# A change to a kernel

A Trainium2 kernel in raw Bass. Each change is traced through the code before it is run; then its result is given, and at the end why.

## The inputs

From the reference program:

~~~python
kernel_name = 'mk_gnn_preln_d2_gnn_r8_460af6'
~~~

The reference program's inputs, by name, type and shape:

~~~text
x: float32 [1250, 512]
src: int32 [21250]
dst: int32 [21250]
node_vec1: float32 [1250, 1]
L0_gnn_f_w1: float32 [64, 16]
L0_gnn_f_b1: float32 [16]
L0_gnn_f_w2: float32 [16, 16]
L0_gnn_f_b2: float32 [16]
L0_gnn_s1_w: float32 [4, 16, 512]
L0_gnn_s1_b: float32 [4, 512]
L0_gnn_b1_w: float32 [4, 16, 512]
L0_gnn_b1_b: float32 [4, 512]
L0_gnn_wq: float32 [4, 512, 512]
L0_gnn_bq: float32 [4, 512]
L0_gnn_wk: float32 [4, 512, 512]
L0_gnn_bk: float32 [4, 512]
L0_gnn_wv: float32 [4, 512, 512]
L0_gnn_bv: float32 [4, 512]
L0_gnn_wo: float32 [4, 512, 512]
L0_gnn_bo: float32 [4, 512]
L0_gnn_s2_w: float32 [4, 16, 512]
L0_gnn_s2_b: float32 [4, 512]
L0_gnn_b2_w: float32 [4, 16, 512]
L0_gnn_b2_b: float32 [4, 512]
L0_gnn_m_w1: float32 [4, 512, 512]
L0_gnn_m_b1: float32 [4, 512]
L0_gnn_m_w2: float32 [4, 512, 512]
L0_gnn_m_b2: float32 [4, 512]
L1_gnn_W1: float32 [512, 512]
L1_gnn_b1: float32 [512]
L1_gnn_W2: float32 [512, 512]
L1_gnn_b2: float32 [512]
~~~

## The kernel

This version passes the check below. Parts that the changes do not touch are left out, as marked.

~~~python
from contextlib import ExitStack
import concourse.bass as bass
from concourse import mybir
ALU = mybir.AluOpType
ACT = mybir.ActivationFunctionType
F32 = mybir.dt.float32
F32R = mybir.dt.float32r
F16 = mybir.dt.float16
BF16 = mybir.dt.bfloat16
I32 = mybir.dt.int32
AX_X = mybir.AxisListType.X
N = 1250
D = 512
E = 21250
# ... lines 15 to 17 left out
C = 16
NFREQ = 32
T = 125
NT = N // T
# ... lines 22 to 24 left out
EC = E // T
TRIO = 3
ECP = EC + TRIO
# ... lines 28 to 39 left out
AHEAD_OF = "sb y yT yTp zC v_e ct ct_t ct_e ttr Te zB k_e Tp q_st qg wa vt".split()
LOW_ROWS = 112
def build(nc, x, src, dst, node_vec1, f_w1, f_b1, f_w2, f_b2, s1_w, s1_b, b1_w, b1_b, wq, bq, wk, bk, wv, bv,
# ... lines 43 to 46 left out
    with ExitStack() as ctx:
# ... lines 48 to 101 left out
        condc = sb("condc", [KC, W], F32R)
        ident = sb("ident", [128, 128])
        cols = sb("cols", [128, 3 * L * KD + KD])
        eps = sb("eps", [T, 1])
        ln_at = sb("ln_at", [T, 1])
        big = sb("big", [T, 1])
        stats = sb("stats", [T, 2, 6])
        mv = sb("mv", [T, 2, 2])
        lnv = sb("lnv", [T, 2])
        r0 = sb("r0", [T, 2])
        nt_a = sb("nt_a", [T, 2])
        nt_b = sb("nt_b", [T, 2])
        nt_c = sb("nt_c", [T, 2])
        rstd = sb("rstd", [T, 2])
        r_zt = region(2 * 4 * D)
        ztmp = place("ztmp", [T, 2, D], F32, r_zt)
        outTl = place("outTl", [128, KD, W], F32R, r_zt)
        nmx = sb("nmx", [T, 2])
        den = sb("den", [T, 2])
        dmx = sb("dmx", [T, 2])
        rden = sb("rden", [T, 2])
        deg = sb("deg", [T, NT])
        dis = sb("dis", [T, NT])
        dis0 = sb("dis0", [T, NT])
        dis_a = sb("dis_a", [T, NT])
        dis_b = sb("dis_b", [T, NT])
        def packer(start, end):
            cur = [start]
            def pack(name, shape, dt=F32):
                here = cur[0]
                n = 1
                for k in shape[1:]:
                    n *= k
                cur[0] += (n * (2 if dt in (F16, BF16) else 4) + 31) // 32 * 32
                assert cur[0] <= end + 31, (name, cur[0] - start)
                return place(name, shape, dt, here)
            return pack
        kv_end = r_kv + 2 * 4 * (KD * N + NT * D)
        late = packer(r_kv, r_kv + 4 * KD * D)
        disb = late("disb", [128, N])
        ones = late("ones", [T, 128])
        behind_w1 = packer(r_kv + 4 * KD * D, r_kv + 4 * 3 * KD * D)
        behind_h = packer(r_kv + 4 * 8 * KD * D, kv_end)
        in_wmS = packer(r_kv + 4 * 3 * KD * D, r_kv + 4 * 8 * KD * D)
        counts = [place_in(f"counts{t}", [T, N]) for t, place_in in
                  enumerate([behind_w1] * 3 + [behind_h] * 3 + [in_wmS] * 4)]
        aggT = in_wmS("aggT", [128, KD, N])
        yT2 = place("yT2", [128, 2, KD, W], F32R, r_kv + 4 * 7 * KD * D)
        hs = place("hs", [T, NT, D], F32, r_wm)
        W2 = place("W2", [128, KD, D], F32, r_pt + 2 * 4 * KD * D)
        xs = place("xs", [T, 8, D], F32, r_pt + 3 * 4 * KD * D)
        late2 = packer(r_pt + 5 * 4 * KD * D, r_bt + 2 * 4 * N)
        diags = late2("diags", [T, N])
        early = packer(r_kv, kv_end)
        early2 = packer(r_bt, r_bt + 2 * 4 * N)
        embT = early2("embT", [2 * NFREQ, N])
        h1T = early("h1T", [C, N])
        oh_src = early("oh_src", [T, 2 * TRIO, N], BF16)
        oh_dst = early("oh_dst", [T, 2 * TRIO, T + 1], BF16)
        iota16 = early("iota16", [T, N], F16)
        iota_i = early("iota_i", [T, N], I32)
        zeros16 = early("zeros16", [T, D], BF16)
        edge_i = early("edge_i", [128, 4, T], I32)
        edge_f = early("edge_f", [128, 4, T])
        edgeT = early("edgeT", [T, 2, ECP])
        nb = early("nb", [2 * NFREQ, N])
        ph = early("ph", [2 * NFREQ, N])
        phr = early("phr", [2 * NFREQ, N])
        condT = early("condT", [C + 1, N])
        blocks = packer(kv_end - 4 * (4 * N + 24), kv_end)
        cblk = [blocks(f"cblk{i}", [T, NT, T]) for i in range(2)]
        ct = [blocks(f"ct{i}", [T, N])[:, :] for i in range(2)]
        in_wm = packer(r_wm, r_wm + 4 * 3 * KD * D)
        c_rows = [in_wm(f"c_rows{i}", [T, N]) for i in range(2)]
        b_rows = [in_wm(f"b_rows{i}", [T, N]) for i in range(2)]
        early3 = packer(r_qg, r_qg + 2 * 4 * KD * W)
        stats_all = early3("stats_all", [T, NT, 6])
        mv_all = early3("mv_all", [T, NT, 2])
        fw1 = early("fw1", [2 * NFREQ, C])
        fw2 = early("fw2", [C, C])
        fb = early("fb", [C, 2])
        freq_i = early("freq_i", [2 * NFREQ, 1], I32)
        freq = early("freq", [2 * NFREQ, 1])
        offs = early("offs", [2 * NFREQ, 1])
        brow = early("brow", [3 * L * KD + KD, 128])
        low_i = early("low_i", [128, NT + 1], I32)
        low = early("low", [128, NT + 1])
        mm_ = early("mm_", [128, 2, 6])
        cand = early("cand", [128, 2, 2 * NT])
        rel = early("rel", [128, 2, 2 * NT])
        red = early("red", [2 * NT, 1])
        rtab = early("rtab", [1, 6 * NT])
        tab = early("tab", [1, 3 * NT], I32)
        tab0 = early("tab0", [1, NT], I32)
        ps = ctx.enter_context(nc.psum_tensor("ps", [128, 8, 512], F32))
        psf = ps[:, :, :].rearrange("p b n -> p (b n)")
        ACC = (0, 1536)
        ps_S = psf[0:T, 0:N]
        ps_sb = ps[0:T, 0:4, :].rearrange("p (u a) n -> p u a n", u=2)
        ps_T = ps[:, 3:6, :]
        ps_yT = ps[:, 4:6, :]
        ps_q = ps[:, 6:8, :]
        CONSTS = 16
# ... lines 205 to 211 stand in the diff
                     "lnz zb zm S ttr exp dmx rden P Tp Te PV oT wo_mm zB st0 st1 qg qgh q_st q_ld khi vt vhi Thi wa_hi wa wm_hi wmS yThi hhi hraw ldG "
                     "h_mm h_e o_mm zC ldB "
                     "g_cnt g_cnt2 g_x zx g_nb g_A g_dg g_diag g_bc g_disb g_hs_mm g_hs g_ag g_agd g_agT g_ft g_fin g_fz g_out z0 settled").split():
            s[name] = sem(name)
        block = ctx.enter_context(nc.Block())
        def rows(ap2):
            return ((0, LOW_ROWS), (LOW_ROWS, T))
        def settled(eng):
            eng.sem_inc(s["settled"], 1)
        @block.sync
        def _(sp):
            def move(to, of, name):
                for a, b in ((0, LOW_ROWS), (LOW_ROWS, T)):
                    sp.dma_start(to[a:b], of[a:b]).then_inc(s[name], 16)
            sp.dma_start(edge_i[0:128, 0, :], src[0:128 * T].rearrange("(j p) -> j p", p=T)).then_inc(s["edge_ld"], 16)
            sp.dma_start(edge_i[0:EC - 128, 1, :], src[128 * T:E].rearrange("(j p) -> j p", p=T)).then_inc(s["edge_ld"], 16)
            sp.dma_start(edge_i[0:128, 2, :], dst[0:128 * T].rearrange("(j p) -> j p", p=T)).then_inc(s["edge_ld"], 16)
            sp.dma_start(edge_i[0:EC - 128, 3, :], dst[128 * T:E].rearrange("(j p) -> j p", p=T)).then_inc(s["edge_ld"], 16)
            sp.dma_start(nb[:, :], node_vec1.rearrange("n a -> a n").to_broadcast([2 * NFREQ, N])).then_inc(s["small_ld"], 16)
            sp.dma_start(fw1[:, :], f_w1).then_inc(s["small_ld"], 16)
            sp.dma_start(fw2[:, :], f_w2).then_inc(s["small_ld"], 16)
            sp.dma_start(fb[:, 0:1], f_b1.rearrange("(c a) -> c a", a=1)).then_inc(s["small_ld"], 16)
            sp.dma_start(fb[:, 1:2], f_b2.rearrange("(c a) -> c a", a=1)).then_inc(s["small_ld"], 16)
            for i, b in enumerate((bq, bk, m_b1)):
                sp.dma_start(brow[i * L * KD:(i + 1) * L * KD, :], b.rearrange("l (k p) -> (l k) p", p=128)).then_inc(s["brow_ld"], 16)
            sp.dma_start(brow[3 * L * KD:3 * L * KD + KD, :], g_b1.rearrange("(k p) -> k p", p=128)).then_inc(s["brow_ld"], 16)
            for t in range(NT):
                move(z[:, t, :], x[t * T:(t + 1) * T, :], "x_ld")
            def load_w(slot, w, name):
                sp.dma_start(slot, w.rearrange("(k p) n -> p k n", p=128)).then_inc(s[name], 16)
            def lay(w, l):
                return w[bass.ds(l, 1)].rearrange("a k n -> (a k) n") if not isinstance(l, int) else w[l]
            def row(b, l):
                return b[bass.ds(l, 1), :] if not isinstance(l, int) else b[l:l + 1, :]
            def load_attn(l, to):
                load_w(to[:, 0], lay(wv, l), "ldA")
                load_w(to[:, 1], lay(wk, l), "ldA")
                load_w(to[:, 2], lay(wq, l), "ldA")
                sp.dma_start(bvb[:, :], row(bv, l).to_broadcast([T, D])).then_inc(s["ldA"], 16)
            def load_ln(l, sw, sbias, bw, bbias):
                for q in (0, 32, 64):
                    sp.dma_start(lnw[q:q + C, 0, :], lay(sw, l)).then_inc(s["ldLN"], 16)
                    sp.dma_start(lnw[q + C:q + C + 1, 0, :], row(sbias, l)).then_inc(s["ldLN"], 16)
                    sp.dma_start(lnw[q:q + C, 1, :], lay(bw, l)).then_inc(s["ldLN"], 16)
                    sp.dma_start(lnw[q + C:q + C + 1, 1, :], row(bbias, l)).then_inc(s["ldLN"], 16)
            def load_o(l):
                load_w(WO, lay(wo, l), "ldO")
            def load_m(l):
                load_w(wm[:, 2], lay(m_w1, l), "ldM")
            def load_output_biases(l):
                sp.wait_ge(s["v_mm"], 2 * NC * (l + 1))
                sp.dma_start(bob[:, :], row(bo, l).to_broadcast([T, D])).then_inc(s["ldB"], 16)
                sp.dma_start(b2b[:, :], row(m_b2, l).to_broadcast([T, D])).then_inc(s["ldB"], 16)
            def load_bias(g, u):
                for a, b in ((0, LOW_ROWS), (LOW_ROWS, T)):
                    start = g * W + u * T + a
                    view = bias_dram[bass.ds(start, b - a), :] if not isinstance(g, int) else bias_dram[start:start + b - a, :]
                    sp.dma_start(bt[a:b, u, :], view).then_inc(s[f"st{u}"], 16)
            def q_view(c):
                return q_dram[c] if isinstance(c, int) else q_dram[bass.ds(c, 1)].rearrange("a p n -> (a p) n")
# ... lines 272 to 276 left out
            for t in range(NT):
                sp.wait_ge(s["ct_e"], AHEAD + 3 * (t + 1))
# ... lines 279 to 294 left out
            def layer(l, last, first=False):
                for i, c in enumerate(PROJECTED[:-1]):
                    sp.wait_ge(s["q_e"], KD * (l * NC + i + 1))
                    sp.dma_start(q_view(c), qc_flat).then_inc(s["q_st"], 16)
                    if first:
# ... lines 300 to 302 left out
                if first:
                    for i in range(2):
                        sp.wait_ge(s[f"bst_out{i}"], 32)
                settled(sp)
# ... lines 307 to 309 left out
                settled(sp)
                load_output_biases(l)
                if first:
# ... lines 313 to 315 left out
                        sp.wait_ge(s[f"bst_out{i}"], NT * 16)
                    load_o(l)
                    load_m(l)
                with sp.Fori(0, NC - 1) as g:
                    G = l * NC + g
                    sp.wait_ge(s["qg"], AHEAD + H * (G + 1))
                    sp.dma_start(qc_flat, q_view(g + 1)).then_inc(s["q_ld"], 16)
                    for u in range(2):
                        sp.wait_ge(s["ttr"], AHEAD + (UNITS * G + UNITS - 1 + u))
                        load_bias(g + 1, u)
                sp.wait_ge(s["lnz"], l + 1)
                settled(sp)
                load_ln(l, s2_w, s2_b, b2_w, b2_b)
                sp.wait_ge(s["ttr"], AHEAD + UNITS * NC * (l + 1))
                settled(sp)
                load_w(m2r[:, :, :], lay(m_w2, l), "ldM2")
                sp.wait_ge(s["lnS"], 2 * l + 2)
                settled(sp)
                if not last:
                    load_ln(l + 1, s1_w, s1_b, b1_w, b1_b)
                sp.wait_ge(s["PV"], H * NC * (l + 1))
                settled(sp)
                if not last:
                    load_attn(l + 1, wa_raw)
                else:
                    load_w(wa_raw[:, 0], g_W1, "ldA")
                    sp.dma_start(bvb[:, :], g_b2.rearrange("(a n) -> a n", a=1).to_broadcast([T, D])).then_inc(s["ldA"], 16)
                    load_x(range(8))
                sp.wait_ge(s["zB"], AHEAD + (2 * NC * (l + 1)))
                settled(sp)
                if not last:
                    load_o(l + 1)
                else:
                    load_x(range(8, NT))
                    load_w(W2[:, :, :], g_W2, "ldG")
                    for t in range(6):
                        move(counts[t], counts_dram[t * T:(t + 1) * T, :], "g_cnt")
                if not last:
                    sp.wait_ge(s["zC"], AHEAD + (2 * NC * (l + 1)))
                    load_m(l + 1)
            layer(0, False, True)
            for l in range(1, L - 1):
                layer(l, False)
            layer(L - 1, True)
            sp.wait_ge(s["o_mm"], 2 * NC * L)
            for t in range(6, NT):
                move(counts[t], counts_dram[t * T:(t + 1) * T, :], "g_cnt2")
            for t in range(NT):
                sp.wait_ge(s["g_fz"], t + 1)
                move(out[t * T:(t + 1) * T, :], z[:, t, :], "g_out")
            sp.wait_ge(s["g_out"], 32 * NT)
        @block.gpsimd
        def _(pool):
            g = nc.gpsimd
            for name in AHEAD_OF:
                pool.sem_inc(s[name], AHEAD)
            for ring in range(2):
                pool.sem_inc(s[f"oh_used{ring}"], TRIO)
            g.memset(ident[:, :], 0.0).then_inc(s["ident"], 1)
            pool.wait_ge(s["ident"], 1)
            g.affine_select(out=ident[:, :], in_=ident[:, :], compare_op=ALU.not_equal, fill=1.0, base=0,
                            pattern=[[-1, 128]], channel_multiplier=1).then_inc(s["ident"], 1)
            g.iota(iota_i[:, :], pattern=[[1, N]], base=0, channel_multiplier=0).then_inc(s["consts"], 1)
            pool.wait_ge(s["consts"], 1)
            g.iota(low_i[:, 0:NT], pattern=[[T, NT]], base=0, channel_multiplier=0).then_inc(s["consts"], 1)
            pool.wait_ge(s["consts"], 2)
            g.iota(low_i[:, NT:NT + 1], pattern=[[0, 1]], base=0, channel_multiplier=1).then_inc(s["consts"], 1)
            pool.wait_ge(s["consts"], 3)
            g.iota(freq_i[0:NFREQ, :], pattern=[[0, 1]], base=1, channel_multiplier=1).then_inc(s["consts"], 1)
            pool.wait_ge(s["consts"], 4)
            g.iota(freq_i[NFREQ:2 * NFREQ, :], pattern=[[0, 1]], base=1, channel_multiplier=1).then_inc(s["consts"], 1)
            pool.wait_ge(s["consts"], 5)
            g.memset(offs[0:NFREQ, :], 0.0).then_inc(s["consts"], 1)
            pool.wait_ge(s["consts"], 6)
            g.memset(offs[NFREQ:2 * NFREQ, :], 0.25).then_inc(s["consts"], 1)
            pool.wait_ge(s["consts"], 7)
            g.memset(edgeT[:, :, EC:ECP], -1.0).then_inc(s["consts"], 1)
            pool.wait_ge(s["consts"], 8)
            g.memset(zeros16[:, :], 0.0).then_inc(s["consts"], 1)
            pool.wait_ge(s["consts"], 9)
            g.memset(eps[:, :], EPS).then_inc(s["consts"], 1)
            pool.wait_ge(s["consts"], 10)
            g.memset(ln_at[:, :], LN_AT).then_inc(s["consts"], 1)
            pool.wait_ge(s["consts"], 11)
            g.memset(big[:, :], BIG).then_inc(s["consts"], 1)
            pool.wait_ge(s["consts"], 12)
            g.memset(condT[:, :], 1.0).then_inc(s["consts"], 1)
            pool.wait_ge(s["consts"], 13)
            g.memset(lnw[:, :, :], 0.0).then_inc(s["consts"], 1)
            pool.wait_ge(s["consts"], 14)
            g.memset(condS[:, :].bitcast(F32), 0.0).then_inc(s["consts"], 1)
# ... lines 407 to 412 stand in the diff
                settled(pool)
                g.tensor_copy(lnS[:, :, :], lnw[:, :, :]).then_inc(s["lnhi"], 1)
                pool.wait_ge(s["lnhi"], i + 1)
                settled(pool)
                q = slice(32, 32 + C + 1)
                g.tensor_tensor(lnS[q, :, :], lnw[q, :, :], lnS[q, :, :].bitcast(F32), ALU.subtract).then_inc(s["lnS"], 1)
                pool.wait_ge(s["lnS"], i + 1)
                settled(pool)
            def cond_chunk(f, c):
# ... lines 422 to 429 stand in the diff
                if isinstance(g_, int) and g_ == 0:
                    pool.wait_ge(s["q_e"], KD * NC * l + KD * (NC - 1) + h + 1)
                else:
                    pool.wait_ge(s["q_ld"], 16 * ((NC - 1) * l + g_))
                settled(pool)
                g.tensor_copy(qg[:, 0, h, :], qc[:, h, :]).then_inc(s["qgh"], 1)
                pool.wait_ge(s["qgh"], H * G + h + 1)
                settled(pool)
                g.tensor_tensor(qg[:, 1, h, :], qc[:, h, :], qg[:, 0, h, :].bitcast(F32), ALU.subtract).then_inc(s["qg"], 1)
            def v_split(l, n, us=range(2)):
                for u in us:
                    i = 2 * (l * NC + n) + u
                    pool.wait_ge(s["vt"], AHEAD + i + 1)
                    settled(pool)
                    vh, vl = (V[:, a, 2 * PROJECTED[n] + u, :] for a in range(2))
                    g.tensor_copy(vh, ztmp[:, u, :]).then_inc(s["vhi"], 1)
                    pool.wait_ge(s["vhi"], i + 1)
                    g.tensor_tensor(vl, ztmp[:, u, :], vh.bitcast(F32), ALU.subtract).then_inc(s["v_e"], 1)
            def attn_bias(l, g_):
                pool.wait_ge(s["ldB"], 32 * (l + 1))
                pool.wait_ge(s["xn"], 2 * NC * l + NC)
                settled(pool)
                for u in range(2):
                    i = 2 * g_ + u
                    z_i = z[:, i, :] if isinstance(i, int) else z[:, bass.ds(i, 1), :].rearrange("p a d -> p (a d)")
                    g.tensor_tensor(z_i, z_i, bob[:, :], ALU.add).then_inc(s["zb"], 1)
            def split_wo(l):
                pool.wait_ge(s["ldO"], 16 * (l + 1))
                settled(pool)
                for k in range(KD):
                    e = g.tensor_copy(WOS[:, 1, k], WO[:, k])
                e.then_inc(s["woh"], 1)
                pool.wait_ge(s["woh"], l + 1)
                settled(pool)
                for k in range(KD):
                    e = g.tensor_tensor(WOS[:, 0, k], WO[:, k], WOS[:, 1, k].bitcast(F32), ALU.subtract)
                e.then_inc(s["woS"], 1)
            def mlp_bias(l, c):
                pool.wait_ge(s["ldB"], 32 * (l + 1))
                pool.wait_ge(s["xn"], 2 * NC * l + NC + c + 1)
                settled(pool)
                for i in (2 * c, 2 * c + 1):
                    g.tensor_tensor(z[:, i, :], z[:, i, :], b2b[:, :], ALU.add).then_inc(s["zm"], 1)
            def add_x(c):
                pool.wait_ge(s["g_x"], 32 * NT)
                pool.wait_ge(s["zC"], AHEAD + 2 * NC * (L - 1) + 2 * (c + 1))
                settled(pool)
                for i in (2 * c, 2 * c + 1):
                    g.tensor_tensor(z[:, i, :], z[:, i, :], xs[:, i, :] if i < 8 else ztmp[:, i - 8, :], ALU.add).then_inc(s["zx"], 1)
            def h_low(l, c, js):
                for j in js:
                    pool.wait_ge(s["hraw"], KD * (l * NC + c) + j + 1)
                    settled(pool)
                    g.tensor_tensor(hT[:, 1, j, :], qc[:, j, :], hT[:, 0, j, :].bitcast(F32), ALU.subtract).then_inc(s["h_e"], 1)
            def layer(l, last):
# ... lines 485 to 496 left out
                with pool.Fori(1, NC - 1) as g_:
# ... lines 498 to 504 left out
                settled(pool)
                g.memset(lnw[:, :, :], 0.0).then_inc(s["lnz"], 1)
                split_ln(2 * l + 1)
# ... lines 508 to 510 left out
                for c in range(NC):
# ... lines 512 to 515 left out
                    if c + 2 == NC and not last:
                        split_ln(2 * l + 2)
# ... lines 518 to 530 left out
        def _(act):
# ... lines 532 to 535 left out
            def h1_out(i):
# ... lines 537 to 539 left out
                sc.activation(h1T[:, a:b], ps[0:C, 7, 0:b - a], ACT.Silu, bias=fb[:, 0:1]).then_inc(s["h1"], 1)
            def cond_out(i):
                a, b = COLS[i]
                act.wait_ge(s["cond_mm"], i + 1)
                sc.activation(condT[0:C, a:b], ps[0:C, 7, 0:b - a], ACT.Identity, bias=fb[:, 1:2]).then_inc(s["condT"], 1)
            def count_out(t):
                act.wait_ge(s["ct_mm"], t + 1)
                if t >= 2:
                    act.wait_ge(s["ct_t"], AHEAD + 3 * (t - 1))
                sc.activation(ct[t % 2], psf[0:T, ACC[t % 2]:ACC[t % 2] + N], ACT.Copy, accum_out=deg[:, t:t + 1]).then_inc(s["ct"], 1)
            def blocks_out(t):
                if t >= 2:
                    act.wait_ge(s[f"cnt_out{t % 2}"], 32 * (t // 2))
                for p, (a, b) in enumerate(PIECES):
                    act.wait_ge(s["ct_t"], AHEAD + (t * 3 + p + 1))
                    sc.activation(cblk[t % 2][:, a:b, :], ps_q[0:T, p % 2, 0:(b - a) * T].rearrange("p (t n) -> p t n", n=T),
                                  ACT.Copy).then_inc(s["ct_e"], 1)
# ... lines 557 to 610 left out
            def q_out(l, n):
                act.wait_ge(s["q_st"], AHEAD + 16 * (l * (NC - 1) + n))
                act.wait_ge(s["qg"], AHEAD + H * NC * l)
                for j in range(KD):
                    if j % 2 == 0:
                        act.wait_ge(s["q_mm"], KD * (l * NC + n) + j + 2)
                        settled(act)
                    sc.activation(qc[:, j, :], ps_q[:, j // 2, (j % 2) * W:(j % 2 + 1) * W], ACT.Identity,
                                  bias=cols[:, bass.ds(l * KD + j, 1)], scale=SCALE).then_inc(s["q_e"], 1)
            def k_out(l, n):
                c = PROJECTED[n]
                for j in range(KD):
                    if j % 2 == 0:
                        act.wait_ge(s["k_mm"], KD * (l * NC + n) + j + 2)
                        settled(act)
                    sc.activation(kT[:, 0, j, c * W:(c + 1) * W], ps_yT[:, j // 2, (j % 2) * W:(j % 2 + 1) * W], ACT.Identity,
                                  bias=cols[:, bass.ds(l * KD + (L * KD + j), 1)]).then_inc(s["khi"], 1)
            def h_out(l, c):
                for j in range(KD):
                    if j % 2 == 0:
                        act.wait_ge(s["h_mm"], KD * (l * NC + c) + j + 2)
                        settled(act)
                    for o, name in ((hT[:, 0, j, :], "hhi"), (qc[:, j, :], "hraw")):
                        sc.activation(o, ps_q[:, j // 2, (j % 2) * W:(j % 2 + 1) * W], ACT.Relu,
                                      bias=cols[:, bass.ds(2 * L * KD + l * KD + j, 1)]).then_inc(s[name], 1)
# ... lines 636 to 695 left out
            def layer(l, last, first=False):
                f = 2 * NC * l
                act.wait_ge(s["zm"], 2 * NC * l)
                for n in range(NC - 1):
# ... lines 700 to 705 left out
                    if first:
# ... lines 707 to 711 left out
                if first:
# ... lines 713 to 715 left out
                with act.Fori(0, NC - 1) as g_:
# ... lines 717 to 764 left out
        def _(dve):
            v = nc.vector
            dve.wait_ge(s["edge_ld"], 16 * 4)
            for i, r in ((0, 128), (1, EC - 128), (2, 128), (3, EC - 128)):
# ... lines 769 to 771 left out
            v.tensor_copy(low[:, :], low_i[:, :]).then_inc(s["prefix"], 1)
            v.tensor_scalar(freq[:, :], freq_i[:, :], 1.0 / 16, None, ALU.mult).then_inc(s["prefix"], 1)
            v.tensor_copy(iota16[:, :], iota_i[:, :]).then_inc(s["prefix"], 1)
            dve.wait_ge(s["prefix"], 2)
            dve.wait_ge(s["edge_f"], 1)
            for hf, r in ((0, 128), (1, EC - 128)):
                v.tensor_reduce(mm_[0:r, hf, 0:1], edge_f[0:r, 2 + hf, :], AX_X, ALU.max)
                v.tensor_reduce(mm_[0:r, hf, 1:2], edge_f[0:r, 2 + hf, :], AX_X, ALU.min)
                v.tensor_scalar(mm_[0:r, hf, 4:5], low[0:r, NT:NT + 1], -1.0, float(ECP - 128 * hf), ALU.mult, ALU.add)
                e = v.tensor_scalar(mm_[0:r, hf, 5:6], low[0:r, NT:NT + 1], float(1 + 128 * hf), None, ALU.add)
            e.then_inc(s["rm"], 1)
            dve.wait_ge(s["rm"], 1)
            for hf, r in ((0, 128), (1, EC - 128)):
                v.tensor_scalar(mm_[0:r, hf, 2:3], mm_[0:r, hf, 1:2], float(-T), None, ALU.add)
                e = v.tensor_scalar(rel[0:r, hf, NT:2 * NT], low[0:r, 0:NT], mm_[0:r, hf, 0:1], None, ALU.is_le)
            e.then_inc(s["rel"], 1)
            dve.wait_ge(s["rel"], 1)
            for hf, r in ((0, 128), (1, EC - 128)):
                e = v.scalar_tensor_tensor(out=rel[0:r, hf, 0:NT], in0=low[0:r, 0:NT], scalar=mm_[0:r, hf, 2:3],
                                           in1=rel[0:r, hf, NT:2 * NT], op0=ALU.is_gt, op1=ALU.mult)
            e.then_inc(s["rel"], 1)
            dve.wait_ge(s["rel"], 2)
            for hf, r in ((0, 128), (1, EC - 128)):
                v.tensor_scalar(cand[0:r, hf, 0:NT], rel[0:r, hf, 0:NT], mm_[0:r, hf, 4:5], None, ALU.mult)
                e = v.tensor_scalar(cand[0:r, hf, NT:2 * NT], rel[0:r, hf, 0:NT], mm_[0:r, hf, 5:6], None, ALU.mult)
            e.then_inc(s["cand"], 1)
            dve.wait_ge(s["edge_t"], 1)
            v.tensor_copy(edgeT[:, :, 0:EC], ps[0:T, 7, 0:2 * EC].rearrange("p (a e) -> p a e", a=2)).then_inc(s["edgeT"], 1)
            dve.wait_ge(s["cand_t"], 1)
            v.tensor_reduce(red[:, :], ps[0:2 * NT, 5, 0:EC], AX_X, ALU.max).then_inc(s["red"], 1)
            dve.wait_ge(s["red_t"], 1)
            n_tab = [0]
            def tab_step(ins):
                n_tab[0] += 1
                ins.then_inc(s["tab"], 1)
                dve.wait_ge(s["tab"], n_tab[0])
            R = [rtab[:, i * NT:(i + 1) * NT] for i in range(6)]
            tab_step(v.tensor_copy(rtab[:, 0:2 * NT], ps[0:1, 5, 256:256 + 2 * NT]))
            tab_step(v.tensor_tensor(R[3], R[0], R[1], ALU.add))
            tab_step(v.tensor_scalar(R[4], R[3], float(-ECP), 1.0, ALU.add, ALU.max))
            tab_step(v.tensor_scalar(R[2], R[0], -1.0, float(ECP), ALU.mult, ALU.add))
            tab_step(v.tensor_scalar(tab[:, 0:NT], R[2], float(ECP - TRIO), None, ALU.min))
            tab_step(v.tensor_scalar(R[1], R[4], 1.0 / TRIO, 1.0 / TRIO, ALU.mult, ALU.add))
            tab_step(v.tensor_scalar(R[5], R[1], MAGIC, -MAGIC, ALU.add, ALU.add))
            tab_step(v.tensor_copy(tab[:, NT:2 * NT], R[5]))
            tab_step(v.memset(rtab[:, 0:2], 0.0))
            for t in range(2, NT, 2):
                tab_step(v.tensor_tensor(rtab[:, t:t + 2], rtab[:, t - 2:t], R[5][:, t - 2:t], ALU.add))
            v.tensor_copy(tab[:, 2 * NT:3 * NT], R[0]).then_inc(s["tabi"], 1)
            dve.wait_ge(s["tabi"], 1)
            dve.wait_ge(s["edgeT"], 1)
            dve.wait_ge(s["prefix"], 3)
            def one_hots(t):
                ring = t % 2
                first = dve.value_load(tab[0:1, t:t + 1], min_val=0, max_val=ECP - TRIO)
                trios = dve.value_load(tab[0:1, NT + t:NT + t + 1], min_val=1, max_val=EC // TRIO + 1)
                before = 0 if t < 2 else dve.value_load(tab[0:1, 2 * NT + t:2 * NT + t + 1], min_val=0, max_val=(EC // TRIO + 1) * NT)
                with dve.Fori(0, trios) as i:
                    used = dve.snap((before + i) * TRIO)
                    chunk0 = dve.snap((first + i * TRIO).with_bounds(min_val=0, max_val=ECP - TRIO))
# ... lines 832 to 839 stand in the diff
                dve.wait_ge(s["small_ld"], 16 * 5)
                v.tensor_scalar(ph[:, :], nb[:, :], freq[:, 0:1], offs[:, 0:1], ALU.mult, ALU.add).then_inc(s["emb_u"], 1)
                dve.wait_ge(s["emb_u"], 1)
                v.tensor_scalar(phr[:, :], ph[:, :], MAGIC, -MAGIC, ALU.add, ALU.add).then_inc(s["emb_r"], 1)
                dve.wait_ge(s["emb_r"], 1)
                v.tensor_tensor(phr[:, :], ph[:, :], phr[:, :], ALU.subtract).then_inc(s["emb_f"], 1)
            def columns():
                dve.wait_ge(s["brow_t"], 1)
                v.tensor_scalar(cols[:, 0:L * KD], ps[:, 6, 0:L * KD], SCALE, None, ALU.mult)
                v.tensor_copy(cols[:, L * KD:], ps[:, 6, L * KD:3 * L * KD + KD]).then_inc(s["cols"], 1)
            def node_stats(tiles):
                dve.wait_ge(s["x_ld"], 32 * NT)
                for t in tiles:
                    e = v.bn_stats(stats_all[:, t, :], z[:, t, :])
                if tiles[-1] == NT - 1:
                    e.then_inc(s["i_st"], 1)
            def node_aggregate():
                dve.wait_ge(s["i_st"], 1)
                for t in range(NT):
                    e = v.bn_aggr(mv_all[:, t, :], stats_all[:, t, :])
                e.then_inc(s["i_st"], 1)
            def node_rstd():
                dve.wait_ge(s["i_st"], 4)
                v.scalar_tensor_tensor(out=dis_a[:, :], in0=mv_all[:, :, 1], scalar=EPS, in1=dis0[:, :], op0=ALU.add,
                                       op1=ALU.mult).then_inc(s["i_st"], 1)
                dve.wait_ge(s["i_st"], 5)
                v.tensor_tensor(dis_b[:, :], dis_a[:, :], dis0[:, :], ALU.mult).then_inc(s["i_st"], 1)
                dve.wait_ge(s["i_st"], 6)
                v.tensor_scalar(dis_a[:, :], dis_b[:, :], -0.5, 1.5, ALU.mult, ALU.add).then_inc(s["i_st"], 1)
                dve.wait_ge(s["i_st"], 7)
                v.tensor_tensor(dis[:, :], dis_a[:, :], dis0[:, :], ALU.mult).then_inc(s["i_st"], 1)
                dve.wait_ge(s["i_st"], 8)
                v.scalar_tensor_tensor(out=dis_b[:, :], in0=mv_all[:, :, 0], scalar=-1.0, in1=dis[:, :], op0=ALU.mult,
                                       op1=ALU.mult).then_inc(s["i_st"], 1)
            def split_wa_lo(i):
                dve.wait_ge(s["wa_hi"], 3 - i)
                v.tensor_tensor(wa[:, i, 1], wm[:, i], wa[:, i, 0].bitcast(F32), ALU.subtract).then_inc(s["wa"], 1)
            def edge_bias(i):
                dve.wait_ge(s["bln"], i + 1)
                dve.wait_ge(s["bmask"], i + 1)
                v.tensor_tensor(b_rows[i % 2][:, :], b_rows[i % 2][:, :], c_rows[i % 2][:, :], ALU.subtract).then_inc(s["bdone"], 1)
            def cond_split():
                dve.wait_ge(s["consts"], CONSTS)
                dve.wait_ge(s["condT"], 3)
                v.tensor_copy(condS[0:C + 1, :], condT[:, :])
                v.tensor_copy(condS[32:32 + C + 1, :], condT[:, :]).then_inc(s["condS0"], 1)
                dve.wait_ge(s["condS0"], 1)
                v.tensor_tensor(condS[64:64 + C + 1, :], condT[:, :], condS[0:C + 1, :].bitcast(F32), ALU.subtract).then_inc(s["condS"], 1)
            def front_stats(f, c):
                for u in range(2):
                    e = v.bn_stats(stats[:, u, :], tile_of(c, u))
                e.then_inc(s["bn"], 1)
                dve.wait_ge(s["bn"], f + 1)
                settled(dve)
                for u in range(2):
                    e = v.bn_aggr(mv[:, u, :], stats[:, u, :])
                e.then_inc(s["stats"], 1)
            def tile_of(c, u):
                i = 2 * c + u
                return z[:, i, :] if isinstance(i, int) else z[:, bass.ds(i, 1), :].rearrange("p a d -> p (a d)")
# ... lines 900 to 943 left out
            def k_out(l, n):
                c = PROJECTED[n]
                for j in range(KD):
                    if j % 2 == 0:
                        dve.wait_ge(s["khi"], KD * (l * NC + n) + j + 2)
                        settled(dve)
                    v.scalar_tensor_tensor(out=kT[:, 1, j, c * W:(c + 1) * W], in0=ps_yT[:, j // 2, (j % 2) * W:(j % 2 + 1) * W],
                                           scalar=cols[:, bass.ds(l * KD + (L * KD + j), 1)],
# ... lines 952 to 958 left out
            def score_max(G, U, u, first=False, own=True):
# ... lines 960 to 963 left out
                elif not first:
                    dve.wait_ge(s["Tp"], AHEAD + (3 * (U - 1)))
                settled(dve)
# ... lines 967 to 1064 left out
            def layer(l, last, first=False):
                f = 2 * NC * l
                dve.wait_ge(s["zC"], AHEAD + f)
                settled(dve)
                for n in range(NC - 1):
# ... lines 1070 to 1072 left out
                    if first:
# ... lines 1074 to 1080 left out
                if first:
# ... lines 1082 to 1084 left out
                if first:
# ... lines 1086 to 1093 left out
                with dve.Fori(0, NC - 1) as g_:
# ... lines 1095 to 1103 left out
                settled(dve)
# ... lines 1105 to 1160 left out
            dve.wait_ge(s["g_cnt"], 32 * 6)
            dve.wait_ge(s["g_cnt2"], 32 * 4)
            for t in range(NT):
                e = v.tensor_tensor(counts[t][:, t * T:(t + 1) * T], counts[t][:, t * T:(t + 1) * T], ident[0:T, 0:T], ALU.add)
            e.then_inc(s["g_A"], 1)
            dve.wait_ge(s["wa"], AHEAD + 3 * L + 1)
            dve.wait_ge(s["g_bc"], 1)
            v.tensor_copy(disb[:, :], psf[:, 1536:1536 + N]).then_inc(s["g_disb"], 1)
            dve.wait_ge(s["g_disb"], 1)
            for j in range(KD):
                o = 1536 * (j % 2)
                for p, (a, b) in enumerate(COLS):
                    dve.wait_ge(s["g_ag"], 3 * j + p + 1)
                    v.tensor_tensor(aggT[:, j, a:b], psf[:, o + a:o + b], disb[:, a:b], ALU.mult).then_inc(s["g_agd"], 1)
            for t in range(NT):
                dve.wait_ge(s["g_hs_mm"], NT + t + 1)
                v.tensor_scalar(hs[:, t, :], ps_q[0:T, t % 2, :], dis[:, t:t + 1], None, ALU.mult).then_inc(s["g_hs"], 1)
            for t in range(NT):
                dve.wait_ge(s["g_ft"], t + 1)
                v.scalar_tensor_tensor(out=ztmp[:, t % 2, :], in0=ps[0:T, t % 2, :], scalar=dis[:, t:t + 1], in1=bvb[:, :],
                                       op0=ALU.mult, op1=ALU.add).then_inc(s["g_fin"], 1)
                dve.wait_ge(s["g_fin"], t + 1)
                v.tensor_tensor(z[:, t, :], z[:, t, :], ztmp[:, t % 2, :], ALU.add).then_inc(s["g_fz"], 1)
        @block.tensor
        def _(pe):
            mm = nc.tensor.matmul
            turn = nc.tensor.transpose
            pe.wait_ge(s["ident"], 2)
            pe.wait_ge(s["edge_f"], 1)
            off = 0
            for i, r in ((0, 128), (1, EC - 128), (2, 128), (3, EC - 128)):
                e = turn(ps[0:T, 7, off:off + r], edge_f[0:r, i, :], ident[0:r, 0:r])
                off += r
            e.then_inc(s["edge_t"], 1)
            pe.wait_ge(s["brow_ld"], 16 * 4)
            nb_ = 3 * L * KD + KD
            turn(ps[:, 6, 0:nb_], brow[:, :], ident[0:nb_, 0:nb_]).then_inc(s["brow_t"], 1)
            pe.wait_ge(s["cand"], 1)
            turn(ps[0:2 * NT, 5, 0:128], cand[:, 0, :], ident[:, :])
            turn(ps[0:2 * NT, 5, 128:EC], cand[0:EC - 128, 1, :], ident[0:EC - 128, 0:EC - 128]).then_inc(s["cand_t"], 1)
            pe.wait_ge(s["red"], 1)
            turn(ps[0:1, 5, 256:256 + 2 * NT], red[:, 0:1], ident[0:2 * NT, 0:2 * NT]).then_inc(s["red_t"], 1)
            def trips(t):
                return pe.value_load(tab[0:1, NT + t:NT + t + 1], min_val=1, max_val=EC // TRIO + 1)
            def trios_ahead(t):
                return 0 if t < 2 else pe.value_load(tab[0:1, 2 * NT + t:2 * NT + t + 1], min_val=0, max_val=(EC // TRIO + 1) * NT)
            def open_counts(t):
                if t >= 2:
                    pe.wait_ge(s["ct"], AHEAD + t - 1)
                for a, b in COLS:
                    mm(psf[0:T, ACC[t % 2] + a:ACC[t % 2] + b], zeros16[:, 0:T], zeros16[:, 0:b - a], start=True, stop=False,
                       skip_group_check=True)
            def count_tile(t, trios, before):
                ring, o = t % 2, ACC[t % 2]
                with pe.Fori(0, trios) as i:
# ... lines 1216 to 1221 stand in the diff
                                   skip_group_check=True)
                        e.then_inc(s[f"oh_used{ring}"], 1)
                following = trips(t + 1) if t + 1 < NT else None
                for a, b in COLS:
                    e = mm(psf[0:T, o + a:o + a + 2], zeros16[:, 0:T], zeros16[:, 0:2], start=False, stop=True, skip_group_check=True)
                e.then_inc(s["ct_mm"], 1)
                return following
            def turn_counts(t, p):
                a, b = PIECES[p]
                if p == 0:
                    pe.wait_ge(s["ct"], AHEAD + t + 1)
                if p != 1:
                    pe.wait_ge(s["ct_e"], AHEAD + 3 * t + p // 2)
                for m in range(a, b):
                    e = turn(ps_q[0:T, p % 2, (m - a) * T:(m - a + 1) * T], ct[t % 2][:, m * T:(m + 1) * T], ident[0:T, 0:T])
                e.then_inc(s["ct_t"], 1)
            pe.wait_ge(s["tabi"], 1)
            pe.wait_ge(s["consts"], EARLY_CONSTS + 1)
            open_counts(0)
            following = count_tile(0, trips(0), 0)
            pe.wait_ge(s["emb"], 1)
            pe.wait_ge(s["small_ld"], 16 * 5)
            pe.wait_ge(s["cols"], 1)
            pe.wait_ge(s["edgeT"], 1)
            def condition(i):
                first, n = i < 3, i % 3
                a, b = COLS[n]
                pe.wait_ge(s["ct_e"], AHEAD + 3 * (i - 1) + 2)
                if not first:
                    pe.wait_ge(s["h1"], n + 1)
                mm(ps[0:C, 7, 0:b - a], (fw1 if first else fw2)[:, :], (embT if first else h1T)[:, a:b], start=True,
                   stop=True).then_inc(s["emb_h" if first else "cond_mm"], 1)
            for t in range(1, NT):
                open_counts(t)
                ahead = trios_ahead(t)
                if t >= 2:
                    turn_counts(t - 2, 2)
                if t <= 6:
                    condition(t - 1)
                following = count_tile(t, following, ahead)
                turn_counts(t - 1, 0)
                if t <= 3:
                    pe.wait_ge(s["h1"], t)
                elif t <= 6:
                    pe.wait_ge(s["condT"], t - 3)
                turn_counts(t - 1, 1)
            def product(out_, lhs, rhs, start, stop):
                for i, (a, b) in enumerate(((0, 0), (0, 1), (1, 0))):
                    e = mm(out_, lhs(a), rhs(b), start=start and i == 0, stop=stop and i == 2)
                return e
            def scale_bias(f, i, turned=None):
                pe.wait_ge(s["condc"], f + 1)
                pe.wait_ge(s["lnS"], i + 1)
                pe.wait_ge(s["y"], AHEAD + f)
                for u in range(2):
# ... lines 1277 to 1405 left out
            def layer(l, last):
# ... lines 1407 to 1412 left out
                settled(pe)
                attn_rest(l * NC, True)
                pe.wait_ge(s["woS"], l + 1)
                settled(pe)
                attn_first(l * NC + 1)
                with pe.Fori(1, NC - 1) as g_:
# ... lines 1419 to 1424 left out
            pe.wait_ge(s["ct"], AHEAD + NT)
# ... lines 1426 to 1430 left out
            pe.wait_ge(s["ct_e"], AHEAD + 3 * NT)
# ... lines 1432 to 1501 left out
~~~

## The check

Each version is built for the chip and then run in the instruction-level simulator with its race detector on. The run must end, and the outputs must be finite and agree with the reference within bounds. A version can fail by a data race, a semaphore race, a deadlock, NaN or inf, wrong values, a read of memory that it has not written, or a refusal by the build. The simulator fills memory that was never written with NaN and refuses most reads of bytes that still belong to an earlier tile.

## Change 1, to the kernel above

~~~diff
--- before.py
+++ after.py
@@ -205,7 +205,7 @@
         EARLY_CONSTS = 8
         s = {}
         for name in ("x_ld edge_ld small_ld brow_ld ident consts edge_f edge_t edgeT brow_t cols emb_u emb_r emb_f emb emb_h "
-                     "h1 cond_mm condT rm rel cand cand_t red red_t tab prefix tabi onehot0 onehot1 oh_used0 oh_used1 ct_mm ct ct_t ct_e "
+                     "h1 cond_mm condT rm rel cand cand_t red red_t tab prefix tabi onehot0 onehot1 onehotd0 onehotd1 oh_used0 oh_used1 ct_mm ct ct_t ct_e "
                      "i_st c_ld0 c_ld1 bln bmask bdone bst_out0 bst_out1 cnt_out0 cnt_out1 condS0 condS lnhi lnS onesr "
                      "bn stats lnv r0 nw xn sb ysc y yTp yT condc condc_used "
                      "ldA ldLN ldO ldM ldM2 woh woS oTh q_mm q_e k_mm k_e v_mm v_e "
@@ -407,6 +407,19 @@
             pool.wait_ge(s["consts"], 15)
             g.memset(lnS[:, :, :].bitcast(F32), 0.0).then_inc(s["consts"], 1)
             pool.wait_ge(s["consts"], CONSTS)
+            def dst_one_hots(t):
+                ring = t % 2
+                first = pool.value_load(tab[0:1, t:t + 1], min_val=0, max_val=ECP - TRIO)
+                trios = pool.value_load(tab[0:1, NT + t:NT + t + 1], min_val=1, max_val=EC // TRIO + 1)
+                before = 0 if t < 2 else pool.value_load(tab[0:1, 2 * NT + t:2 * NT + t + 1], min_val=0, max_val=(EC // TRIO + 1) * NT)
+                with pool.Fori(0, trios) as i:
+                    used = pool.snap((before + i) * TRIO)
+                    chunk0 = pool.snap((first + i * TRIO).with_bounds(min_val=0, max_val=ECP - TRIO))
+                    for b in range(TRIO):
+                        slot = ring * TRIO + b
+                        pool.wait_ge(s[f"oh_used{ring}"], used + (b + 1))
+                        g.tensor_tensor(oh_dst[:, slot, 0:T], iota16[:, t * T:(t + 1) * T],
+                                        edgeT[:, 1, bass.ds(chunk0 + b, 1)].to_broadcast([T, T]), ALU.is_equal).then_inc(s[f"onehotd{ring}"], 1)
             def split_ln(i):
                 pool.wait_ge(s["ldLN"], 192 * (i + 1))
                 pool.wait_ge(s["sb"], AHEAD + NC * i)
@@ -422,8 +435,14 @@
                 pool.wait_ge(s["sb"], AHEAD + f)
                 settled(pool)
                 g.tensor_copy(condc[:, :], condS[:, bass.ds(c * W, W)].bitcast(F32)).then_inc(s["condc"], 1)
+            pool.wait_ge(s["tabi"], 1)
+            pool.wait_ge(s["edgeT"], 1)
+            pool.wait_ge(s["prefix"], 3)
+            for t in range(NT):
+                dst_one_hots(t)
+                if t == NT - 3:
+                    split_ln(0)
             pool.wait_ge(s["condS"], 1)
-            split_ln(0)
             cond_chunk(0, PROJECTED[0])
             def q_head(l, g_, h):
                 G = l * NC + g_
@@ -832,8 +851,6 @@
                     for b in range(TRIO):
                         slot = ring * TRIO + b
                         dve.wait_ge(s[f"oh_used{ring}"], used + (b + 1))
-                        v.tensor_scalar(oh_dst[:, slot, 0:T], iota16[:, t * T:(t + 1) * T],
-                                        edgeT[:, 1, bass.ds(chunk0 + b, 1)], None, ALU.is_equal)
                         v.tensor_scalar(oh_src[:, slot, :], iota16[:, :], edgeT[:, 0, bass.ds(chunk0 + b, 1)], None,
                                         ALU.is_equal).then_inc(s[f"onehot{ring}"], 1)
             def embed():
@@ -1216,6 +1233,7 @@
                     done = pe.snap((before + i) * TRIO)
                     for q in range(TRIO):
                         slot = ring * TRIO + q
+                        pe.wait_ge(s[f"onehotd{ring}"], done + (q + 1))
                         pe.wait_ge(s[f"onehot{ring}"], done + (q + 1))
                         for a, b in COLS:
                             e = mm(psf[0:T, o + a:o + b], oh_dst[:, slot, 0:T], oh_src[:, slot, a:b], start=False, stop=False,
~~~

### Trace

1. Hunks in order.
   - Names: adds semaphores `onehotd0` and `onehotd1`.
   - Pool: adds `dst_one_hots(t)`, which reads `tab`, `iota16` and `edgeT` and writes `oh_dst` slots 0..5. It waits on `oh_used{ring}` and increments `onehotd{ring}`.
   - Pool: adds waits on `tabi`, `edgeT` and `prefix`, then a loop over NT = 10 tiles. `split_ln(0)` moves into it at t = 7, ahead of the `condS` wait.
   - DVE: the `oh_dst` write goes. The `oh_src` write and its `onehot{ring}` increment stay.
   - PE: adds a wait on `onehotd{ring}` at `done + (q + 1)` before the existing one.

2. Names. `s[f"onehotd{ring}"]` resolves for ring 0 and 1. The printed list holds roughly 140 names against the 256 on the core, of which some are reserved, so two more likely fit.

3. Operands of the new instruction. The output is `oh_dst[:, slot, 0:T]`, [125, 125] BF16. In0 is `iota16[:, t*T:(t+1)*T]`, [125, 125] FP16. In1 is one FP32 column of `edgeT`, [125, 1], broadcast to [125, 125]. All three lie in SBUF and start at partition 0, and no PSUM is touched, so the ban on GpSimd in PSUM does not bite. The partition dimension keeps its row step and the step of 0 lies in the free dimension, so it is an ordinary element step. Each column of iota16 is an integer of at most 1249, exact in FP16, and the result is 0 or 1, exact in BF16. The comparison equals the removed `tensor_scalar` one. The Trainium skill does not list which comparison operations GpSimd takes in TENSOR_TENSOR. That remains a small build risk.

4. Are the sources written before Pool reads them?
   - `iota16` is the third `prefix` increment, and Pool waits `prefix` 3.
   - `edgeT[:, :, 0:EC]` is DVE's, with `edgeT` 1, also waited. Columns 170..172 are Pool's own memset, which signals `consts`, and Pool waited `CONSTS` before.
   - `tab` 0..9 and 10..19 come from `tab_step`, each waited by DVE. The last third signals `tabi` after them, and Pool waits `tabi` 1.

   The highest column read is `first` + 3*(trios-1) + 2. The assumed bound on `chunk0` is 170, giving 172, inside ECP = 173. It is the same arithmetic DVE uses for `oh_src`.

5. Ring 0, first trips. Pool puts TRIO = 3 on `oh_used0` at its start. For t = 0, `before` = 0. At i = 0, `used` = 0 and the waits are 1, 2, 3, already met. Slots 0, 1, 2 are written and `onehotd0` becomes 1, 2, 3 as they complete. PE at i = 0 waits `onehotd0` >= 1 and `onehot0` >= 1, multiplies slot 0 over three COLS pieces, and the last piece raises `oh_used0` to 4. Pool at i = 1 waits 3+1 = 4 and rewrites slot 0. The matmul's own increment fires on completion and matmuls complete in order, so the earlier two pieces have read slot 0 as well.

6. Middle and last trips. With K trios in tile 0, tile 2 uses `before` = tab[22], the running sum R[0][2] = K. At i = 0, `used` = 3K and the wait is 3K+1. PE has raised `oh_used0` to 3+3K only after finishing all K trios, and the value 3K+1 is met once slot 0's last use in tile 0 is done. PE's `done` is also 3K, with a wait of 3K+1 on `onehotd0`, the first increment of tile 2. Tile 9, ring 1, takes the sum over tiles 1, 3, 5, 7 in the same way. Every engine reads the same trip count `tab[NT + t]`, so increments and waits balance.

7. Can a wait be met by the wrong increment? `onehotd0` has one incrementer, Pool. Could a later slot's completion count for an earlier one? That would take cores finishing instructions out of order, but each core serves its own 16 partitions in order and completion joins all eight, so it does not arise. `oh_used` is raised by Pool's opening `sem_inc` and then by PE. PE's first increment depends on `onehotd`, which Pool gives after that opening. This is ordered.

8. Does dropping the DVE `oh_dst` write strand something? DVE's remaining instruction carries the `onehot` increment. It still waits on `oh_used`, so `oh_src` reuse is guarded. `oh_dst` now has Pool as its sole writer, guarded by step 5. `oh_dst` and `oh_src` are distinct `early` allocations.

9. Later reuse of the `early` bytes (kT/V region). K writes on ACT wait `k_mm`, and DVE's low half waits `khi`. PE issues `k_mm` after all count tiles, and each tile's matmuls waited on Pool's one-hots, so Pool's reads of `iota16` and `edgeT` are finished. Pool's final value_load of `tab` precedes its last one-hots in its own stream. `v_split` on Pool comes later in program order. The same chain covers it.

10. Does Pool's delay make a cycle? `tabi`, `edgeT` and `prefix` need edge loads, PE transposes on `ident` 2, and DVE, and none of these awaits new Pool work. PE tile t needs Pool tile t, trip by trip, and each trip of Pool tile t needs `oh_used` only from PE's earlier trips in the same ring or from Pool's opening `sem_inc`. ACT drains counts from PE. `condS` needs `condT` 3, from conditions at PE t = 4..6, and Pool reaches its `condS` wait after every tile without having needed it. `condc` is first needed in `scale_bias`, whose definition follows the count loop. No cycle appears there.

11. `split_ln(0)` at t = 7 sits before tiles 8 and 9. It waits `ldLN` 192 and `sb` AHEAD, the latter given by Pool. The 12 DMAs of `load_ln` give 192. Where does SP issue the layer 0 load? The lines 272 to 276 and 279 to 294 are left out, around the loop that waits `ct_e` for each t. If the load followed the whole loop, `ct_e` for tile 9 would need Pool tile 9, and Pool would stand at t = 7. If it is issued before the loop or in it at an early t, nothing blocks: with Pool having issued tiles 0..7, PE finishes tile 7, `turn_counts(6, ..)` runs 0 and 1, and tile 6's third piece waits for `open_counts(8)`, which needs only ACT. So `ct_e` up to tile 6 complete is reachable. The printed lines do not decide this.

12. The data in `split_ln(0)`: `lnw` and `lnS` were memset under `consts`, awaited to CONSTS. `lnS[q]` reads its copy after `lnhi` 1. Moving it ahead of `condS` removes no dependency, since it never reads `condS`. `cond_chunk` keeps its own order behind the `condS` wait.

13. Weighing. No race, miscount or uninitialised read follows from the printed code. The riskiest new access is Pool's rewrite of an `oh_dst` slot while PE may still read it, closed by `pool.wait_ge(s[f"oh_used{ring}"], used + (b + 1))`, with PE's side closed by the `onehotd` wait. The leftover doubts are the place of the first LN load (a deadlock if late) and acceptance of the GpSimd comparison. The forecast is a pass.

Verdict before the run: it passes the check (chance of passing: 80 in 100).

### Result

The version was refused by the build.

~~~text
AssertionError: tensor_tensor on nc.gpsimd: is_equal with in0 dt.float16, in1 dt.float32 and out dt.bfloat16 has no Pool-engine datapath: with a floating-point out the Pool engine runs only pow, or add, subtract and mult on floating-point inputs (neuron-cc: NCC_IBIR766 "the Pool engine only supports pow/add/subtract/mult for float TensorTensor", or NCC_IXCG966 / NCC_IXCG083 when in0 is a 32- or 64-bit integer); use nc.vector.tensor_tensor
  line 1517, in kernel: build(nc, *args)
  line 367, in build: @block.gpsimd
  line 442, in _: dst_one_hots(t)
  line 421, in dst_one_hots: g.tensor_tensor(oh_dst[:, slot, 0:T], iota16[:, t * T:(t + 1) * T],
~~~

## Trying a fix

The build refuses the new `g.tensor_tensor(oh_dst[:, slot, 0:T], ...)`: with a floating-point output, Pool's TensorTensor runs only pow, add, subtract and mult. Here `is_equal` compares FP16 `iota16` with FP32 `edgeT` and writes BF16 `oh_dst`. Step 3 raised this build risk but left it open; change 1 set it off by turning DVE's `tensor_scalar` into a TensorTensor with a broadcast operand. The other printed Pool `tensor_tensor` calls only add or subtract. The repair must keep the comparison on Pool in a form without a second tensor. `edgeT` supplies one FP32 value per partition, so `tensor_scalar` takes it directly as its pointer scalar, and the 0 or 1 results stay the same. Moving it to `nc.vector`, as the message suggests, would undo the change.

~~~diff
--- before.py
+++ after.py
@@ -419,6 +419,6 @@
                         slot = ring * TRIO + b
                         pool.wait_ge(s[f"oh_used{ring}"], used + (b + 1))
-                        g.tensor_tensor(oh_dst[:, slot, 0:T], iota16[:, t * T:(t + 1) * T],
-                                        edgeT[:, 1, bass.ds(chunk0 + b, 1)].to_broadcast([T, T]), ALU.is_equal).then_inc(s[f"onehotd{ring}"], 1)
+                        g.tensor_scalar(oh_dst[:, slot, 0:T], iota16[:, t * T:(t + 1) * T],
+                                        edgeT[:, 1, bass.ds(chunk0 + b, 1)], None, ALU.is_equal).then_inc(s[f"onehotd{ring}"], 1)
             def split_ln(i):
                 pool.wait_ge(s["ldLN"], 192 * (i + 1))
~~~

The refused instruction is replaced by the `tensor_scalar` form that DVE ran with these same operands, so the TensorTensor rule no longer applies. Slots, waits and the `onehotd` count are unchanged. Two risks remain: Pool may refuse `is_equal` in this form as well, and the first LN load, likely in left-out lines, may come too late for `split_ln(0)` at t = 7. Neither looks likely, so a pass is expected. Chance of passing: 77 in 100.

The patched version passed the check.

The run confirms that the builder takes `is_equal` on Pool as `tensor_scalar` with `edgeT`'s column as the scalar, and that the whole version, `split_ln(0)` at t = 7 included, ends with right values; the patched version was not run on a chip. The patch cures the fault for the check. It adds no wait and gives up no part of the change, since the destination one-hots stay on Pool.

## Why change 1 failed

The deciding rule stands in the build's message: with a floating-point output, Pool's `tensor_tensor` has no `is_equal`. The patched version's pass adds that the instruction form counts as well. Before the change these lines were safe because the Vector engine did the same `is_equal` with one tensor and a per-partition scalar. The patched version keeps that form on Pool.

On a chip. The build refuses this version, so no program exists and nothing reaches a chip.

The trace in hindsight. Step 3 went wrong in weighing what it saw. It called the acceptance of the comparison "a small build risk", and step 13 let it go into a forecast of a pass. The agreement of values that it showed says nothing of whether Pool has the instruction. The printed code gave a warning: every Pool `tensor_tensor` printed in the kernel uses `ALU.add` or `ALU.subtract`, while the removed line did its `is_equal` on another engine and in another form. That is a reason for doubt; the rule itself is taken from the message.

Step 11 left the place of the first `lnw` load open. The patched version keeps `split_ln(0)` at t = 7 and its run ended, so that load does not come too late for it.

To carry over. When an elementwise instruction is put on Pool as `tensor_tensor`, check its ALU operation against the output and input dtypes: with a floating-point output, Pool's `tensor_tensor` takes only pow, or add, subtract and mult on floating-point inputs, by the build's message.
